# A change to a kernel

A Trainium2 kernel in raw Bass. Each change is traced through the code before it is run; then its result is given, and at the end why.

## The inputs

The reference program's inputs, by name, type and shape:

~~~text
x: float32 [4, 512, 128]
ctx_1024: float32 [4, 154, 128]
mask_SxS2_bk1: bool [512, 154]
mask_BxS2_bf0: bool [4, 154]
L0_attn_W_q: float32 [128, 128]
L0_attn_b_q: float32 [128]
L0_attn_W_k: float32 [128, 128]
L0_attn_b_k: float32 [128]
L0_attn_W_v: float32 [128, 128]
L0_attn_b_v: float32 [128]
L0_attn_W_o: float32 [128, 128]
L0_attn_b_o: float32 [128]
L0_xattn_Wq: float32 [128, 128]
L0_xattn_bq: float32 [128]
L0_xattn_Wk: float32 [128, 128]
L0_xattn_bk: float32 [128]
L0_xattn_Wv: float32 [128, 128]
L0_xattn_bv: float32 [128]
L0_xattn_Wo: float32 [128, 128]
L0_xattn_bo: float32 [128]
L0_ffn_Wg: float32 [8, 128]
L0_ffn_W1: float32 [8, 128, 512]
L0_ffn_b1: float32 [8, 512]
L0_ffn_W2: float32 [8, 512, 128]
L0_ffn_b2: float32 [8, 128]
L1_attn_Wq: float32 [128, 128]
L1_attn_bq: float32 [128]
L1_attn_Wk: float32 [128, 128]
L1_attn_bk: float32 [128]
L1_attn_Wv: float32 [128, 128]
L1_attn_bv: float32 [128]
L1_attn_Wo: float32 [128, 128]
L1_attn_bo: float32 [128]
L1_attn_rel_k: float32 [257, 8]
L1_attn_rel_v: float32 [257, 8]
L1_xattn_Wq: float32 [128, 128]
L1_xattn_bq: float32 [128]
L1_xattn_Wk: float32 [128, 128]
L1_xattn_bk: float32 [128]
L1_xattn_Wv: float32 [128, 128]
L1_xattn_bv: float32 [128]
L1_xattn_Wo: float32 [128, 128]
L1_xattn_bo: float32 [128]
L1_ffn_g1: float32 [128]
L1_ffn_g2: float32 [128]
L1_ffn_wq: float32 [128, 1024]
L1_ffn_wk: float32 [128, 256]
L1_ffn_wv: float32 [128, 256]
L1_ffn_wo: float32 [1024, 128]
L1_ffn_router_w: float32 [128, 8]
L1_ffn_router_b: float32 [8]
L1_ffn_w1: float32 [8, 128, 256]
L1_ffn_w2: float32 [8, 128, 256]
L1_ffn_w3: float32 [8, 256, 128]
~~~

## The kernel

This version passes the check below. Parts that the changes do not touch are left out, as marked.

~~~python
from contextlib import ExitStack
import concourse.bass as bass
from concourse import mybir
ALU = mybir.AluOpType
ACT = mybir.ActivationFunctionType
AX = mybir.AxisListType
F32 = mybir.dt.float32
BF16 = mybir.dt.bfloat16
P = 128
B = 4
S = 512
NT = S // P
H = 16
DK = P // H
KS = 154
KP = 160
# ... lines 17 to 19 left out
GR = P // NG4
KW = 256
MASKED = -1e30
# ... lines 23 to 25 left out
E1, HID1 = 8, 512
E2, HID2 = 8, 256
CAP = B * S // 8
NTT = B * NT
REGION = 2560
NS = NTT + E1 - 1
XROWS = E1 * REGION + 24 * P
NZ = -(-XROWS // P // 4 // 4)
NXB = 6
HQ, HKV, KD = 16, 4, 64
NG = HQ // HKV
NU = S // DK
# ... lines 38 to 46 left out
ROWB = ["A_bk", "A_bv", "A_bo", "B_bv", "B_bo", "D_bv", "D_bo", "E_bv", "E_bo", "F_g1", "F_g2", "G_rb", "rank", "index"]
# ... lines 48 to 50 left out
class Chain:
    def __init__(self, eng, sem, per_turn):
        self.eng, self.sem, self.per_turn = eng, sem, per_turn
# ... lines 54 to 56 left out
    def __call__(self, ins):
        self.n += 1
        ins.then_inc(self.sem, 1)
        self.eng.wait_ge(self.sem, self.base + self.n)
    def mark(self, ins):
        self.n += 1
        ins.then_inc(self.sem, 1)
        return self.n
    def wait(self, n):
        self.eng.wait_ge(self.sem, self.base + n)
    def end(self):
        assert self.n == self.per_turn, (self.n, self.per_turn)
def decoder(nc, t, out, last="G"):
# ... lines 70 to 72 left out
    with ctx:
        def sb(name, shape, dt=F32):
            return ctx.enter_context(nc.sbuf_tensor(name, shape, dt))
        def sem(name):
            return ctx.enter_context(nc.semaphore(name))
        ps = ctx.enter_context(nc.psum_tensor("ps", [P, 8, 512], F32))
# ... lines 79 to 84 left out
        row = {n: rowb[:, i, :] for i, n in enumerate(ROWB)}
        identb = sb("identb", [P, P], BF16)
        cpick = sb("cpick", [P, 2, P], BF16)
        cmask = sb("cmask", [P, 2, P], BF16)
# ... lines 89 to 96 left out
        xmask = sb("xmask", [P, 2, KW], BF16)
        amask = sb("amask", [P, NT, KW], BF16)
        kmask = sb("kmask", [P, B, KW], BF16)
        sel = sb("sel", [P, NPER, P], BF16)
        xmaskT = sb("xmaskT", [P, NPER, KP], BF16)
# ... lines 102 to 105 left out
        rk = sb("rk", [P, RKW])
        rkc = sb("rkc", [P, 2])
# ... lines 108 to 115 stand in the diff
        fwq, fwk = (a.rearrange("p (m n) -> p m n", m=2) for a in (fwq, fwk))
        fwo, gw3 = (a.rearrange("p (m n) -> p m n", n=P) for a in (fwo, gw3))
        gw1, gw2 = (a.rearrange("p (e n) -> p e n", e=E2) for a in (gw1, gw2))
# ... lines 119 to 121 left out
        gwr = sb("gwr", [P, E2])
# ... lines 123 to 140 left out
        slot4 = sb("slot4", [P, NTT], mybir.dt.int32)
        rows4 = sb("rows4", [P, NS], mybir.dt.int32)
        expert4 = sb("expert4", [P, NS], mybir.dt.int32)
        carry, csum, base8, ntile, tend, tcnt = (sb("c_" + n, [P, E1]) for n in ("carry", "sum", "base", "nt", "tend", "cnt"))
        before8 = sb("c_before", [P, E1, E1])
        s_e, s_n, s_row, s_t = (sb("c_s" + n, [P, NS]) for n in ("e", "n", "row", "t"))
# ... lines 147 to 150 left out
        def cut(n):
            used[0] += n
            assert used[0] <= ARENA, used[0]
            return arena[:, used[0] - n:used[0]]
# ... lines 155 to 167 stand in the diff
        DH = dict(A=(0, 0), B=(0, 1), C=(0, 2), E=(1, 0), F=(1, 1), G=(1, 2))
        s_aq, s_akv, s_aqr, s_akvr, s_akvp, s_abd, s_aout, s_aao, s_aT, s_aTc = map(sem, (
# ... lines 170 to 172 left out
        XA["B"] = XA["E"] = {n: sem(f"s_x_{n}") for n in (
                "kv", "kt", "vrep", "kbd", "vs", "qp", "qt", "mask", "sc", "top", "mt", "mT", "mTc", "st", "exp", "pv", "o")}
# ... lines 175 to 189 left out
        amask_in, kmask_in = (cut(NT * KS).bitcast(mybir.dt.int32).rearrange("p (t k) -> p t k", k=KS) for _ in range(2))
        causal_in = cut(4 * P).rearrange("p (a n) -> p a n", n=P)
        assert used[0] <= X_END
        used[0] = X_END + NT * P
        xmask_in = cut(2 * KP).rearrange("p (t k) -> p t k", k=KP)
# ... lines 195 to 210 left out
                ins = nc.tensor.transpose(ps[:, 0, i * P:(i + 1) * P], src[:, i, :], c["ident"])
            ins.then_inc(s["tr"], 1)
            pe.wait_ge(s["xT"], at + 1)
        def act_transpose(act, b, k):
            ph, at = turn(k, b)
            act.wait_ge(SH[ph]["tr"], at + 1)
            nc.scalar.copy(xnT[:, :], ps[:, 0, :]).then_inc(SH[ph]["xT"], 1)
        def dve_norm(dve, ch, b, k, keep=None, src=x, dst=xn):
# ... lines 219 to 260 left out
        def dve_residual(dve, ch, b, ph, g, src=x, dst=x):
# ... lines 262 to 265 left out
        def pe_A(pe, b):
            pe_X_context(pe, b, "B")
            pe_transpose(pe, b, "A")
            if b:
                pe.wait_ge(SC["seen"], b)
# ... lines 271 to 284 left out
            if b:
                pe.wait_ge(SC["slot"], b)
# ... lines 287 to 298 left out
        def act_A(act, b):
# ... lines 300 to 305 left out
            nc.scalar.copy(aoT[:, :], ps[:, 1, :]).then_inc(s_aTc, 1)
        def dve_A(dve, ch, b):
# ... lines 308 to 315 stand in the diff
            for z in range(2):
                dve.wait_ge(s_akv, b * NT + 2 * z + 2)
                o = ps[:, 2 + z, :].rearrange("p (a n) -> p a n", a=2)
                wide = lambda n: row[n].unsqueeze(1).to_broadcast([P, 2, P])
# ... lines 320 to 337 left out
            ch(nc.vector.reciprocal(TA["den"], TA["den"]))
            for i in range(NT):
                nc.vector.tensor_tensor(TA["ao"][:, i * P:(i + 1) * P].rearrange("p (h e) -> p h e", h=H),
                                        o[:, i, 0:P].rearrange("p (h e) -> p h e", h=H),
                                        den[:, i, :].unsqueeze(2).to_broadcast([P, H, DK]), ALU.mult).then_inc(s_aao, 1)
            nc.vector.tensor_tensor(bmask, amask[:, :, 0:KP], kmask[:, b:b + 1, 0:KP].to_broadcast([P, NT, KP]), ALU.min)\
                .then_inc(XA["B"]["mask"], 1)
            dve.wait_ge(XA["B"]["mask"], b + 1)
            ch(nc.vector.tensor_reduce(TX["open"], bmask[:, :, 0:KS], AX.X, ALU.max))
            ch(nc.vector.tensor_scalar(TX["gate"], TX["open"], MASKED / 2, None, ALU.is_gt))
            ch(nc.vector.reciprocal(TX["open"], TX["gate"]))
            ch(nc.vector.tensor_tensor(TX["gate"], TX["gate"], TX["open"], ALU.mult))
# ... lines 350 to 353 left out
        def pe_X_context(pe, b, k):
# ... lines 355 to 357 left out
            nc.tensor.matmul(ps[:, XBANK[k], 0:KP], w[k + "_k"], flat[:, 0:KP], start=True, stop=True).then_inc(s["kv"], 1)
# ... lines 359 to 362 left out
        def pe_X(pe, b, k):
# ... lines 364 to 366 left out
            mask = bmask if k == "B" else xmask
            pe.wait_ge(s["kbd"], both(k, b) + 1)
            pe.wait_ge(s["qt"], both(k, b) + 1)
            if k == "B":
                pe.wait_ge(s["mask"], both(k, b) + 1)
            def scores(n):
# ... lines 373 to 376 left out
                for g in range(NG4):
                    rows = slice(GR * g, GR * (g + 1))
# ... lines 379 to 387 left out
            def keys(j):
                for g in range(NG4):
# ... lines 390 to 392 left out
                    rows = slice(GR * g, GR * (g + 1))
                    nc.tensor.matmul(ps[:, n % 6, :], kbd[rows, j * P:(j + 1) * P], q_t[rows, :], start=True, stop=False,
                                     skip_group_check=True, tile_position=(GR * g, 0))
            def shift(j):
                for g in range(NG4):
                    rows = slice(GR * g, GR * (g + 1))
# ... lines 399 to 455 left out
        def act_X(act, b, k):
# ... lines 457 to 468 left out
            nc.scalar.copy(mT[:, :], ps[:, 4, :]).then_inc(s["mTc"], 1)
# ... lines 470 to 478 left out
        def dve_X_values(dve, b, k):
            s = XA[k]
            dve.wait_ge(s["kv"], both(k, b) * 2 + 2)
            nc.vector.tensor_tensor(TX["vrep"].rearrange("p (a n) -> p a n", a=NPER),
                                    ps[:, XBANK[k] + 1:XBANK[k] + 3, :].rearrange("p a n -> p (a n)")[:, 0:NPER * P]
                                    .rearrange("p (a n) -> p a n", a=NPER),
                                    row[k + "_bv"].unsqueeze(1).to_broadcast([P, NPER, P]), ALU.add).then_inc(s["vrep"], 1)
        def dve_X(dve, ch, b, k):
            s = XA[k]
# ... lines 488 to 493 stand in the diff
            for n in range(NXH):
                i, hp, bank = n // 2, n % 2, 4 * (n % 2)
                dve.wait_ge(s["sc"], both(k, b) * NXH + n + 1)
                nc.vector.tensor_reduce(top_x[:, i, :, 2 * hp:2 * hp + 2],
                                        ps[:, bank:bank + NG4, 0:2 * KP].rearrange("p g (h k) -> p g h k", h=2)[:, :, :, 0:KS],
                                        AX.X, ALU.max).then_inc(s["top"], 1)
# ... lines 500 to 524 left out
        def pool_X(pool, b, k):
            s = XA[k]
            pool.wait_ge(s["kt"], both(k, b) + 1)
            nc.gpsimd.tensor_tensor(kbd.rearrange("p (h k) -> p h k", h=HG), TX["kt"].unsqueeze(1).to_broadcast([P, HG, KP]),
                                    m4.unsqueeze(2).to_broadcast([P, HG, KP]), ALU.mult).then_inc(s["kbd"], 1)
# ... lines 530 to 537 left out
        def dve_first(ch, logits, best, oh, done=None, then=None):
# ... lines 539 to 546 left out
        SC = {n: sem("s_c_" + n) for n in ("gate", "seen", "oh", "rank", "slot", "zero", "sent", "count", "table", "w1", "tx", "xt", "h", "hs",
                                           "y", "yb")}
        SC_ld = [sem("s_c_ld%d" % i) for i in range(NXB)]
        SC_st = [sem("s_c_st%d" % i) for i in range(4)]
        SC_yg = [sem("s_c_yg%d" % i) for i in range(B)]
# ... lines 552 to 559 left out
        xs_d = nc.dram_tensor("xs_d", (XROWS, P), F32, kind="Internal").ap()
        mine = lambda a, b: a[:, b * NT:(b + 1) * NT]
        def pe_C_gate(pe, b):
# ... lines 563 to 565 left out
                                       start=True, stop=True)
            ins.then_inc(SC["gate"], 1)
# ... lines 568 to 574 stand in the diff
                    ins = nc.tensor.matmul(ps[:, 2 + j, i * P:(i + 1) * P], amask[:, i, at:at + P], identb[:, :],
                                           start=True, stop=True)
                ins.then_inc(s_flip, 1)
            for j in range(NPER):
                at = j * P % KP
                nc.tensor.matmul(ps[:, j // 4, j % 4 * P:j % 4 * P + P], selw[:, j, :], identb[:, :], start=True, stop=True)
                o = ps[:, 7, j * KP:(j + 1) * KP] if j < 3 else ps[:, 1, P + (j - 3) * KP:P + (j - 2) * KP]
                nc.tensor.matmul(o[:, 0:P], xmask[:, 0, at:at + P], identb[:, :], start=True, stop=True)
# ... lines 583 to 587 left out
        def act_masks(act):
            for j in (0, 2, 4):
                act.wait_ge(s_flip, j + 1)
                nc.scalar.copy(amaskT[:, j, :], ps[:, 2 + j, :]).then_inc(s_flipped, 1)
            act.wait_ge(s_flip, NPER + 1)
            nc.scalar.copy(sel[:, 0:4, :].rearrange("p a n -> p (a n)"), ps[:, 0, :]).then_inc(s_flipped, 1)
        def dve_masks(dve):
# ... lines 595 to 598 left out
            nc.vector.tensor_copy(sel[:, 4, :], ps[:, 1, 0:P]).then_inc(s_flipped, 1)
            flat = xmaskT[:, :, :].rearrange("p j n -> p (j n)")
# ... lines 601 to 619 stand in the diff
            act_transpose(act, b, "C")
        def dve_C_gate(dve, ch, b):
            dve_norm(dve, ch, b, "C", src=own_x(b), dst=own_xn(b))
        def dve_C_choose(dve, ch, b):
            dve.wait_ge(SC["gate"], b + 1)
            nc.vector.tensor_copy(clog, ps[:, 1, 0:NT * E1].rearrange("p (i e) -> p i e", i=NT)).then_inc(SC["seen"], 1)
            dve.wait_ge(SC["seen"], b + 1)
            dve_first(ch, clog, gs["m1"], mine(oh4, b), lambda ins: ins.then_inc(SC["oh"], 1))
        def pe_C_rank(pe, b):
            pe.wait_ge(SC["oh"], b + 1)
            if b:
                pe.wait_ge(SC["slot"], b)
            rank = ps[:, 7, 0:NT * E1]
            nc.tensor.matmul(rank, c["tri"], mine(oh4, b).rearrange("p i e -> p (i e)"), start=True, stop=False, skip_group_check=True)
# ... lines 634 to 640 left out
            ins.then_inc(SC["rank"], 1)
        def dve_C_slot(dve, ch, b):
            dve.wait_ge(SC["oh"], b + 1)
            ch(nc.vector.tensor_reduce(csum[:, :], mine(oh4, b).rearrange("p i e -> p e i"), AX.X, ALU.add))
            dve.wait_ge(SC["rank"], b + 1)
# ... lines 646 to 653 left out
            nc.vector.tensor_copy(mine(slot4, b), gs["top"][:, :]).then_inc(SC["slot"], 1)
        def pool_C_send(pool, b):
            pool.wait_ge(SC["slot"], b + 1)
            if b == 0:
                pool.wait_ge(SC["zero"], 16 * 4)
            for n in range(b * NT, (b + 1) * NT):
                nc.gpsimd.indirect_dma_start(xs_d, bass.IndirectOffsetOnAxis(ap=slot4[:, n:n + 1], axis=0), XN4[:, n, :], None)\
                    .then_inc(SC["sent"], 16)
        def pe_C(pe):
            pe_C_rank(pe, B - 1)
            pe.wait_ge(SC["slot"], B)
            nc.tensor.matmul(ps[:, 0, 0:E1], c["ones"], carry[:, :], start=True, stop=True).then_inc(SC["count"], 1)
            pe.wait_ge(SC["table"], 1)
            def flip(s):
                pe.wait_ge(SC_ld[s % NXB], 16 * (s // NXB + 1))
                if s >= 2:
                    pe.wait_ge(SC["xt"], s - 1)
                nc.tensor.transpose(ps[:, s % 2, 0:P], XB[s % NXB], c["ident"]).then_inc(SC["tx"], 1)
            def hidden(s):
                e = nc.tensor.value_load(expert4[0:1, s:s + 1], min_val=0, max_val=E1 - 1)
                pe.wait_ge(SC["w1"], s + 1)
# ... lines 675 to 712 left out
        def dve_tiles(ch, done):
            V = nc.vector
            index = row["index"]
# ... lines 716 to 734 left out
        def dve_C(dve, ch):
# ... lines 736 to 739 left out
            dve_tiles(ch, SC["table"])
            dve.wait_ge(SC["table"], 1)
            def copy(s):
                dve.wait_ge(SC["tx"], s + 1)
                if s >= 2:
                    dve.wait_ge(SC["h"], s - 1)
                V.tensor_copy(TC[f"xT{s % 2}"], ps[:, s % 2, 0:P]).then_inc(SC["xt"], 1)
            copy(0)
            copy(1)
            for s in range(NS):
# ... lines 750 to 753 left out
                if s >= 4:
                    dve.wait_ge(SC_st[s % 4], 16 * (s // 4))
                V.tensor_tensor(TC[f"y{s % 4}"], ps[:, 4 + s % 2, 0:P], b2all[:, bass.ds(e, 1), :].rearrange("p o n -> p (o n)"),
                                ALU.add).then_inc(SC["yb"], 1)
        def dve_C_add(dve, ch, b):
            dve.wait_ge(SC_yg[b], 16 * NT)
# ... lines 760 to 762 left out
        def sp_C(sp):
            sp.wait_ge(SC["sent"], 16 * NTT)
            sp.wait_ge(SC["table"], 1)
            def load(s):
                r = sp.value_load(rows4[0:1, s:s + 1], min_val=0, max_val=XROWS - P)
                if s >= NXB:
                    sp.wait_ge(SC["tx"], s - NXB + 1)
                sp.dma_start(XB[s % NXB], xs_d[bass.ds(r, P), :]).then_inc(SC_ld[s % NXB], 16)
            for s in range(NXB):
                load(s)
            for s in range(NS):
                r = sp.value_load(rows4[0:1, s:s + 1], min_val=0, max_val=XROWS - P)
                sp.wait_ge(SC["yb"], s + 1)
                sp.dma_start(xs_d[bass.ds(r, P), :], TC[f"y{s % 4}"]).then_inc(SC_st[s % 4], 16)
                if s + NXB < NS:
                    load(s + NXB)
        def pool_C(pool):
            pool.wait_ge(SC["table"], 1)
            for s in range(NS):
# ... lines 782 to 784 left out
                nc.gpsimd.tensor_copy(TC[f"w{s % 2}"], cw1[:, bass.ds(e, 1), :].rearrange("p o n -> p (o n)")).then_inc(SC["w1"], 1)
            for z in range(4):
                pool.wait_ge(SC_st[z], 16 * len(range(z, NS, 4)))
            for n in range(NTT):
                nc.gpsimd.indirect_dma_start(YG[:, n, :], None, xs_d, bass.IndirectOffsetOnAxis(ap=slot4[:, n:n + 1], axis=0))\
                    .then_inc(SC_yg[n // NT], 16)
        SDq = [sem("s_d_ldq%d" % i) for i in range(2)]
        SD = {n: sem("s_d_" + n) for n in ("qsp", "ldk", "ldv", "kp", "kt", "qt", "v", "spill", "ld", "a", "rk", "rv", "sc", "max", "exp", "t", "pta",
                                           "ptv", "pv", "oex", "sum", "rin", "ee", "r", "yn", "y2", "yst", "ao", "at")}
        used[0] = 0
        NW = NU // 4
        QD = NU // 2
# ... lines 797 to 804 stand in the diff
        KT, VT = (tmp[:, :], q_t[:, :]), (xnT[:, :], xn[:, :, :].rearrange("p i n -> p (i n)"))
        QO = x[:, :, :].rearrange("p i n -> p (i n)")
# ... lines 807 to 814 left out
        q_s, k_s, v_s, x_s, y1_s, y2_s = (nc.dram_tensor(n, (B, P, S), F32, kind="Internal").ap()
                                          for n in ("q_s", "k_s", "v_s", "x_s", "y1_s", "y2_s"))
# ... lines 817 to 906 left out
        def sp_D_other(sp, b, g, halves=(0, 1)):
# ... lines 908 to 933 left out
        def pe_D(pe):
            def scores(Q):
# ... lines 936 to 951 left out
                for par in range(2):
                    for z in range(2):
# ... lines 954 to 956 left out
                        r0 = k0 - 8 * u + (RK0 if z == 0 else P)
# ... lines 958 to 966 left out
                    ins = nc.tensor.transpose(ps[:, TB[j % 2], i * P:(i + 1) * P], PB[k % 6][:, i * P:(i + 1) * P], c["ident"])
# ... lines 968 to 1045 left out
        def act_D(act):
# ... lines 1047 to 1053 left out
            def copy(k):
                Q, j = k // 4, k % 4
                act.wait_ge(SD["t"], k + 1)
                if Q >= 2:
                    act.wait_ge(SD["pv"], 4 * (Q - 1))
                if Q == 0:
                    act.wait_ge(SD["spill"], 48 * B)
                nc.scalar.copy(PT[:, Q % 2, j, :], ps[:, TB[0], :]).then_inc(SD["pta"], 1)
# ... lines 1062 to 1080 left out
        def dve_D(dve):
# ... lines 1082 to 1086 left out
            def copy(k):
                Q, j = k // 4, k % 4
                dve.wait_ge(SD["t"], k + 1)
                if Q >= 2:
                    dve.wait_ge(SD["pv"], 4 * (Q - 1))
                nc.vector.tensor_copy(PT[:, Q % 2, j, :], ps[:, TB[1], :]).then_inc(SD["ptv"], 1)
            def pick(Q):
# ... lines 1094 to 1209 left out
        own4, other4, x4 = (rv[:, i * B * S:(i + 1) * B * S] for i in range(3))
# ... lines 1211 to 1352 left out
        def act_F(act, b):
# ... lines 1354 to 1367 left out
            def copy(n, h):
                wd = (unit(n)[1] + 1) * P
                act.wait_ge(SF["t"], b * 2 * NUF + 2 * n + h + 1)
                if n == 0 and h == 0:
                    act.wait_ge(SF["qr"], b * NTQ + NTQ)
                if n >= 2:
                    act.wait_ge(SF["pv"], b * 2 * NUF + 2 * (n - 1))
                nc.scalar.copy(PTF[n % 2][h][:, 0:wd], ps[:, FTB[h], 0:wd]).then_inc(SF["ptc"], 1)
# ... lines 1376 to 1444 left out
        def pool_F(pool, b):
            for a in range(NTQ):
# ... lines 1447 to 1463 stand in the diff
            pe_transpose(pe, b, "G", yn4(b))
            for i in range(NT):
                ins = nc.tensor.matmul(ps[:, 7, i * E2:(i + 1) * E2], xnT[:, i * P:(i + 1) * P], gwr[:, :],
                                       start=True, stop=True)
            ins.then_inc(SG["gate"], 1)
# ... lines 1469 to 1471 left out
        def act_G_second(act, b):
            act.wait_ge(SG["d"], b + 1)
            nc.scalar.activation(gs["e2"][:, :], gs["t1"][:, :], ACT.Exp).then_inc(SG["e2"], 1)
        def dve_G_gate(dve, ch, b):
# ... lines 1476 to 1478 left out
            dve.wait_ge(SG["gate"], b + 1)
# ... lines 1480 to 1485 left out
            dve_first(ch, junk, gs["m2"], ohk[:, :, 1, :], lambda ins: ins.then_inc(SG["oh"], 1),
                      lambda: V.tensor_tensor(gs["t1"][:, :], gs["m2"][:, :], gs["m1"][:, :], ALU.subtract).then_inc(SG["d"], 1))
        def pe_G_count(pe, b):
            pe.wait_ge(SG["oh"], b + 1)
            if b:
                pe.wait_ge(SG["pick"], b)
            cum = ps[:, 7, 64:64 + NT * CE]
            nc.tensor.matmul(cum, c["tri"], TG["oh"], start=True, stop=False, skip_group_check=True)
# ... lines 1494 to 1500 left out
            ins.then_inc(SG["cum"], 1)
        def dve_G_seen(dve, b):
            dve.wait_ge(SG["cum"], b + 1)
            nc.vector.tensor_copy(TG["cum"], ps[:, 7, 64:64 + NT * CE]).then_inc(SG["seen"], 1)
        def dve_G_pick(dve, ch, b):
            V = nc.vector
            lg, oh1, oh2, pos, junk = (gt[n][:, :, :] for n in ("logit", "oh1", "oh2", "pos", "junk"))
            S_ = {n: a[:, :] for n, a in gs.items()}
            ohk = TG["oh"].rearrange("p (i k e) -> p i k e", i=NT, k=2)
            cum = TG["cum"].rearrange("p (i k e) -> p i k e", i=NT, k=2)
            dve.wait_ge(SG["e2"], b + 1)
# ... lines 1512 to 1514 left out
            dve.wait_ge(SG["seen"], b + 1)
# ... lines 1516 to 1520 left out
            idx = row["index"][:, 0:E2].unsqueeze(1).to_broadcast([P, NT, E2])
            V.tensor_reduce(S_["t1"], oh1, AX.X, ALU.add)
            V.tensor_reduce(S_["t2"], oh2, AX.X, ALU.add)
            V.tensor_tensor(pos, oh1, idx, ALU.mult)
            ch(V.tensor_tensor(lg, oh2, idx, ALU.mult))
            V.tensor_reduce(S_["a1"], pos, AX.X, ALU.add)
            V.tensor_reduce(S_["a2"], lg, AX.X, ALU.add)
            V.tensor_tensor(S_["cy"], S_["s1"], S_["t1"], ALU.mult)
            ch(V.tensor_tensor(S_["cz"], S_["s2"], S_["t2"], ALU.mult))
# ... lines 1530 to 1536 stand in the diff
                ins = V.scalar_tensor_tensor(xo4(b)[:, i, :], yn4(b)[:, i, :], gs["cz"][:, i:i + 1], xo4(b)[:, i, :], ALU.mult, ALU.add)
            ch(ins)
        GB = 5
        def pe_G_rank(pe, b):
            pe.wait_ge(SG["pick"], b + 1)
            if b:
                pe.wait_ge(SG["slot"], b)
            rank = ps[:, GB, 0:NT * E2]
            nc.tensor.matmul(rank, c["tri"], mine(oh4, b).rearrange("p i e -> p (i e)"), start=True, stop=False, skip_group_check=True)
# ... lines 1546 to 1552 left out
            ins.then_inc(SG["rank"], 1)
        def dve_G_slot(dve, ch, b):
            pos = gt["pos"][:, :, :]
            ch(nc.vector.tensor_reduce(csum[:, :], mine(oh4, b).rearrange("p i e -> p e i"), AX.X, ALU.add))
            dve.wait_ge(SG["rank"], b + 1)
# ... lines 1558 to 1561 left out
            ch(nc.vector.tensor_tensor(pos, ps[:, GB, 0:NT * E2].rearrange("p (i e) -> p i e", i=NT),
                                       base8[:, :].unsqueeze(1).to_broadcast([P, NT, E2]), ALU.add))
            ch(nc.vector.tensor_tensor(pos, pos, mine(oh4, b), ALU.mult))
            ch(nc.vector.tensor_reduce(gs["top"][:, :], pos, AX.X, ALU.add))
# ... lines 1566 to 1574 stand in the diff
            pe.wait_ge(SG["table"], 1)
            def flip(s):
# ... lines 1577 to 1583 stand in the diff
                pe.wait_ge(SC["xt"], NS + s + 1)
                if s >= 2:
                    pe.wait_ge(SG["p"], s - 1)
                for j in range(2 * NC2):
                    ins = nc.tensor.matmul(ps[:, 2 + j // NC2 + 2 * (s % 2), j % NC2 * P:j % NC2 * P + P],
                                           TG[f"w{s % 2}"][:, j * P:(j + 1) * P], TG[f"xT{s % 2}"], start=True, stop=True)
                ins.then_inc(SC["h"], 1)
                return e
            def result(s, e):
                pe.wait_ge(SC["hs"], NS * NC1 + s + 1)
                if s >= 2:
                    pe.wait_ge(SC["yb"], NS + s - 1)
# ... lines 1596 to 1609 left out
        def act_G(act):
            nc.scalar.activation(warm[:, 19:20], c["ones"][:, 0:1], ACT.Gelu)
            def linear(s):
                act.wait_ge(SC["h"], NS + s + 1)
# ... lines 1614 to 1619 stand in the diff
                if s >= 2:
                    act.wait_ge(SC["y"], NS + s - 1)
# ... lines 1622 to 1627 stand in the diff
            dve_tiles(ch, SG["table"])
            def copy(s):
                dve.wait_ge(SC["tx"], NS + s + 1)
                if s >= 2:
                    dve.wait_ge(SC["h"], NS + s - 1)
                V.tensor_copy(TG[f"xT{s % 2}"], ps[:, s % 2, 0:P]).then_inc(SC["xt"], 1)
            def product(s):
# ... lines 1635 to 1637 left out
                dve.wait_ge(SG["a"], s + 1)
                V.tensor_tensor(TG[f"p{s % 2}"], ps[:, 2 + 2 * (s % 2), 0:HID2], TG[f"a{s % 2}"], ALU.mult).then_inc(SG["p"], 1)
            copy(0)
            copy(1)
            product(0)
            for s in range(NS):
                if s + 2 < NS:
                    copy(s + 2)
                if s + 1 < NS:
                    product(s + 1)
# ... lines 1648 to 1689 stand in the diff
                  ["fwq", "fwk", "fwv", "fwo", "gwr", "gw1", "gw2", "gw3"]]
        CAUSAL_IN = {f"causal{h}{z}": (HALVES[h], HALVES[z], slice(z, 4, 2)) for h in range(2) for z in range(2)}
        GROUPS[1] += list(CAUSAL_IN)
        NR = ROWB.index("B_bo") + 1
        HEAD_IN = dict(rowb_a=t["rowb"][0:NR].unsqueeze(0).to_broadcast([P, NR, P]),
# ... lines 1695 to 1697 left out
                       xmask_in=t["xmask_in"][:, 0:2, :])
# ... lines 1699 to 1708 left out
        def _(sp):
# ... lines 1710 to 1716 left out
            def load_group(names, landed):
                for name in names:
# ... lines 1719 to 1731 left out
                    sp.dma_start(dst[tuple(slice(None) for _ in dst.shape)], src).then_inc(landed, 16)
# ... lines 1733 to 1737 left out
            for z in range(4):
                zero = xs_d.rearrange("(p r) d -> p (r d)", p=P).rearrange("p (r d) -> p r d", d=S)
                sp.dma_start(zero[:, z * NZ:min((z + 1) * NZ, XROWS // P // 4), :],
                             onehot[:, :, :].rearrange("p i n -> p (i n)").unsqueeze(1)
                             .to_broadcast([P, min((z + 1) * NZ, XROWS // P // 4) - z * NZ, S])).then_inc(SC["zero"], 16)
# ... lines 1743 to 1756 left out
            sp.dma_start(rot[:, :, :], t["rot"]).then_inc(s_const[4], 16)
            for b in range(B):
                sp_D1(sp, b)
            for b in range(B - 1):
# ... lines 1761 to 1770 stand in the diff
            pe.wait_ge(s_prep, 1)
            for b in range(B):
# ... lines 1773 to 1777 left out
                if b == 0:
                    pe.wait_ge(s_const[2], 16 * len(GROUPS[2]))
                pe_C_gate(pe, b)
            pe_C(pe)
            for b in range(B):
                pe_D0(pe, b)
# ... lines 1784 to 1789 stand in the diff
                pe_F(pe, b)
                pe_G_gate(pe, b)
# ... lines 1792 to 1795 left out
        def _(act):
            act.wait_ge(s_const[0], 16 * len(GROUPS[0]))
# ... lines 1798 to 1805 left out
            act.wait_ge(s_const[3], 16 * len(GROUPS[3]))
# ... lines 1807 to 1815 left out
        def _(dve):
            dve.wait_ge(s_const[0], 16 * len(GROUPS[0]))
            nc.vector.tensor_copy(identb[:, :], c["ident"]).then_inc(s_prep, 1)
            dve.wait_ge(s_zero, 1)
            nc.vector.tensor_reduce(m4, c["block"].rearrange("p (g h d) -> p h g d", g=4, h=4)[:, :, :, 0], AX.X, ALU.add)\
                .then_inc(s_prep, 1)
            nc.vector.tensor_reduce(m8, c["block"].rearrange("p (z i d) -> p i z d", z=2, i=DK)[:, :, :, 0], AX.X, ALU.add)\
                .then_inc(s_prep, 1)
            ch = Chain(dve, SH[0]["ch"], 0)
            ch.turn(0)
            for b in range(B):
# ... lines 1827 to 1830 left out
                if b == 0:
                    dve.wait_ge(s_const[1], 16 * len(GROUPS[1]))
                    ch(nc.vector.tensor_scalar(base8[:, :], row["index"][:, 0:E1], float(REGION), 1.0, ALU.mult, ALU.subtract))
                    ch(nc.vector.tensor_tensor(before8[:, :, :], row["index"][:, 0:E1].unsqueeze(2).to_broadcast([P, E1, E1]),
                                               row["index"][:, 0:E1].unsqueeze(1).to_broadcast([P, E1, E1]), ALU.is_ge))
            dve.wait_ge(s_const[2], 16 * len(GROUPS[2]))
# ... lines 1837 to 1839 left out
            dve.wait_ge(s_const[3], 16 * len(GROUPS[3]))
            for z in range(2):
# ... lines 1842 to 1853 stand in the diff
                dve_F(dve, ch, b)
                dve_G_gate(dve, ch, b)
# ... lines 1856 to 1860 left out
        def _(pool):
            pool.wait_ge(s_const[0], 16 * len(GROUPS[0]))
            nc.gpsimd.memset(onehot[:, :, :], 0.0)
            nc.gpsimd.memset(ohsum[:, :], 0.0).then_inc(s_zero, 1)
# ... lines 1865 to 1871 stand in the diff
                                              vmask[:, :, 0:GR:DK].unsqueeze(2).to_broadcast([P, NPER, NG4, HG]), ALU.subtract)
            ins.then_inc(s_zero, 1)
            pool.wait_ge(s_prep, 3)
            for b in range(B):
# ... lines 1876 to 1878 left out
                if 1 <= b <= 2:
                    pool.wait_ge(s_const[3], 16 * len(GROUPS[3]))
                    pool.wait_ge(XA["B"]["mt"], b + 1)
                    part = rv[:, (b - 1) * RVZ:b * RVZ].rearrange("p (t d) -> p t d", d=DK)
                    nc.gpsimd.tensor_tensor(part, part, rvc[:, b - 1, :].unsqueeze(1).to_broadcast([P, RKW, DK]), ALU.subtract)\
# ... lines 1884 to 1889 stand in the diff
                pool_X(pool, b, "E")
                if b:
# ... lines 1892 to 1894 left out
            pool_G(pool)
# ... lines 1896 to 1923 left out
    vec.update(F_g1=g["L1_ffn_g1"], F_g2=g["L1_ffn_g2"], G_rb=rb, rank=(E1 - r).astype(f), index=r.astype(f))
# ... lines 1925 to 1991 left out
~~~

## The check

Each version is built for the chip and then run in the instruction-level simulator with its race detector on. The run must end, and the outputs must be finite and agree with the reference within bounds. A version can fail by a data race, a semaphore race, a deadlock, NaN or inf, wrong values, a read of memory that it has not written, or a refusal by the build. The simulator fills memory that was never written with NaN and refuses most reads of bytes that still belong to an earlier tile.

## Change 1, to the kernel above

~~~diff
--- before.py
+++ after.py
@@ -108,8 +108,9 @@
         rvc = sb("rvc", [P, 2, DK])
         rv = sb("rv", [P, RVS * DK])
         cwg = sb("cwg", [P, E1])
-        cw1 = sb("cw1", [P, E1, HID1])
-        cw2 = sb("cw2", [P, E1 * HID1 // P, P])
+        cw = sb("cw", [P, 2 * E1 * HID1])
+        cw1 = cw[:, 0:E1 * HID1].rearrange("p (e n) -> p e n", e=E1)
+        cw2 = cw[:, E1 * HID1:2 * E1 * HID1].rearrange("p (m n) -> p m n", n=P)
         LATE = [2 * HQ * KD, 2 * HKV * KD, HKV * KD, HQ * KD // P * P, E2 * HID2, E2 * HID2, E2 * HID2 // P * P]
         late = sb("late", [P, sum(LATE)])
         fwq, fwk, fwv, fwo, gw1, gw2, gw3 = (late[:, sum(LATE[:i]):sum(LATE[:i + 1])] for i in range(len(LATE)))
@@ -155,13 +156,12 @@
         b2all = arena[:, ARENA - E1 * P:ARENA].rearrange("p (e n) -> p e n", e=E1)
         s_const = [sem("s_const%d" % i) for i in range(5)]
         s_prep = sem("s_prep")
+        s_mask = sem("s_mask")
         s_zero = sem("s_zero")
         s_own = sem("s_own")
         s_flip = sem("s_flip")
         s_flipped = sem("s_flipped")
         SH = [{n: sem(f"s_{n}{i}") for n in ("x", "ctx", "xn", "var", "root", "tr", "xT", "ch", "wo")} for i in range(2)]
-        s_store = sem("s_store")
-        s_xout = sem("s_xout")
         NLN = (3, NX3)
         NNORM = (3, [0, 1, 3, 4][NX3])
         NWO = (2, 1 + (NX3 > 0))
@@ -308,8 +308,6 @@
             dve_norm(dve, ch, b, "A", src=xin)
             if b:
                 dve_C_choose(dve, ch, b - 1)
-            else:
-                dve_prepare(dve)
             dve_X_values(dve, b, "B")
             v1 = TA["v1"].rearrange("p (a n) -> p a n", a=NT)
             nc.vector.memset(v1[:, :, P:AW], 1.0)
@@ -488,6 +486,7 @@
             y = own_x(b) if k == "B" else x
             dve_norm(dve, ch, b, k, src=y)
             if k == "B" and b == 0:
+                dve_prepare(dve)
                 dve_masks(dve)
             if k == "E" and b:
                 dve_G_seen(dve, b - 1)
@@ -568,7 +567,7 @@
         def pe_masks(pe):
             pe.wait_ge(SH[0]["xn"], turn("B", 0)[1] * NT + 1)
             pe.wait_ge(s_zero, 2)
-            pe.wait_ge(s_prep, 4)
+            pe.wait_ge(s_mask, 1)
             for j in range(NPER):
                 at = j * P % KP
                 for i in range(NT):
@@ -601,19 +600,21 @@
             nc.vector.tensor_copy(flat[:, 0:3 * KP], ps[:, 7, 0:3 * KP]).then_inc(s_flipped, 1)
             nc.vector.tensor_copy(flat[:, 3 * KP:5 * KP], ps[:, 1, P:P + 2 * KP]).then_inc(s_flipped, 1)
             nc.vector.tensor_copy(kcol[:, :, :].rearrange("p b j -> p (b j)"), ps[:, 1, 480:480 + B * NPER]).then_inc(s_flipped, 1)
+        def pool_prepare(pool):
+            pool.wait_ge(s_const[1], 16 * len(GROUPS[1]))
+            nc.gpsimd.tensor_copy(xmask[:, :, 0:KP], xmask_in)
+            nc.gpsimd.tensor_copy(xmask[:, :, KP:KW], xmask_in[:, :, 0:KW - KP])
+            for mask, given in ((amask, amask_in), (kmask, kmask_in)):
+                nc.gpsimd.memset(mask[:, :, KS:KP], MASKED)
+                nc.gpsimd.tensor_scalar(mask[:, :, 0:KS], given[:, :, :], MASKED, None, ALU.mult)
+                ins = nc.gpsimd.tensor_scalar(mask[:, :, KP:KW], given[:, :, 0:KW - KP], MASKED, None, ALU.mult)
+            ins.then_inc(s_mask, 1)
+            nc.gpsimd.tensor_copy(cpick[:, :, :], causal_in[:, 0:2, :])
+            nc.gpsimd.tensor_copy(cmask[:, :, :], causal_in[:, 2:4, :]).then_inc(s_mask, 1)
         def dve_prepare(dve):
             dve.wait_ge(s_const[1], 16 * len(GROUPS[1]))
-            nc.vector.tensor_copy(xmask[:, :, 0:KP], xmask_in)
-            nc.vector.tensor_copy(xmask[:, :, KP:KW], xmask_in[:, :, 0:KW - KP])
-            for mask, given in ((amask, amask_in), (kmask, kmask_in)):
-                nc.vector.memset(mask[:, :, KS:KP], MASKED)
-                nc.vector.tensor_scalar(mask[:, :, 0:KS], given[:, :, :], MASKED, None, ALU.mult)
-                ins = nc.vector.tensor_scalar(mask[:, :, KP:KW], given[:, :, 0:KW - KP], MASKED, None, ALU.mult)
-            ins.then_inc(s_prep, 1)
-            nc.vector.tensor_copy(cpick[:, :, :], causal_in[:, 0:2, :])
-            nc.vector.tensor_copy(cmask[:, :, :], causal_in[:, 2:4, :])
             nc.vector.tensor_reduce(pcol[:, :], vmask[:, :, :], AX.X, ALU.max).then_inc(s_prep, 1)
-            dve.wait_ge(s_prep, 5)
+            dve.wait_ge(s_prep, 4)
             nc.vector.tensor_scalar(pcol[:, :], pcol[:, :], 1.0, -MASKED, ALU.subtract, ALU.mult).then_inc(s_prep, 1)
         def act_C_gate(act, b):
             act_root(act, b, "C")
@@ -797,8 +798,8 @@
         GW = P // 4
         PT = cut(2 * 4 * S).rearrange("p (q j n) -> p q j n", q=2, j=4)
         ALL = [cut(2 * QD * GW).rearrange("p (z u h i) -> p z u h i", z=2, u=QD, h=4) for _ in range(2)]
-        AI = [a.rearrange("p (u n) -> p u n", u=QD) for a in (cw1[:, :, :].rearrange("p e n -> p (e n)"),
-                                                            cw2[:, :, :].rearrange("p e n -> p (e n)"))]
+        AI = [a.rearrange("p (u n) -> p u n", u=QD) for a in (cw[:, 0:E1 * HID1],
+                                                            cw[:, E1 * HID1:2 * E1 * HID1])]
         yraw = cut(2 * S)
         PB = [cut(S) for _ in range(4)] + [rot[:, 3, :], aoT[:, :]]
         E1R, E2R = rot[:, 0, :], rot[:, 1:3, :].rearrange("p a n -> p (a n)")
@@ -1447,17 +1448,22 @@
                 pool.wait_ge(SF["qm"], b * 2 * NTQ + 2 * a + 2)
                 nc.gpsimd.tensor_tensor(TF["q%d" % a], TF["t%d" % (a % 2)], TF["u%d" % (a % 2)], ALU.add)\
                     .then_inc(SF["qr"], 1)
-        SG = {n: sem("s_g_" + n) for n in ("gate", "d", "e2", "oh", "cum", "seen", "pick", "rank", "slot", "count", "table", "a", "p")}
+        SG = {n: sem("s_g_" + n) for n in ("gate", "d", "e2", "oh", "cum", "seen", "pick", "rank", "slot", "count", "table", "a", "p", "zero", "idx")}
         ld_c, st_c = ([len(range(z, NS, n)) for z in range(n)] for n in (NXB, 4))
         NC2 = HID2 // P
         used[0] = 0
-        XBG = [cut(P) for _ in range(NXB)]
+        GW4 = 2 * P + 2
+        G4 = cw[:, 0:NTT * GW4].rearrange("p (t n) -> p t n", n=GW4)
+        XBG = [cut(GW4) for _ in range(NXB)]
+        g_p = sb("g_p", [P, 1])
+        gidx = sb("g_idx", [P, 4], mybir.dt.int32)
+        gs_d = nc.dram_tensor("gs_d", (XROWS, GW4), F32, kind="Internal").ap()
+        out_rows = out.rearrange("b s d -> (b s) d")
         TG = dict(**{f"xT{z}": cut(P) for z in range(2)}, **{f"w{z}": cut(2 * HID2) for z in range(2)},
                   **{n + str(z): cut(HID2) for n in "aph" for z in range(2)}, **{f"y{z}": cut(P) for z in range(4)})
         TG.update(oh=sb("g_oh", [P, NT * 2 * E2])[:, :], cum=sb("g_cum", [P, NT * 2 * E2])[:, :], sum=sb("g_sum", [P, 2 * E2])[:, :])
-        cy4 = sb("g_cy", [P, NTT])
-        tiles_of = lambda a, b: a[:, b * S:(b + 1) * S].rearrange("p (i n) -> p i n", i=NT)
-        yn4, xo4, yg4 = (lambda b, a=a: tiles_of(a, b) for a in (own4, x4, other4))
+        yn4, xo4 = (lambda b, k=k: G4[:, b * NT:(b + 1) * NT, k * P:(k + 1) * P] for k in range(2))
+        cy4 = lambda b: G4[:, b * NT:(b + 1) * NT, 2 * P]
         gw12 = late[:, sum(LATE[:4]):sum(LATE[:6])].rearrange("p (m e n) -> p m e n", m=2, e=E2)
         CE = 2 * E2
         def pe_G_gate(pe, b):
@@ -1530,7 +1536,7 @@
             V.tensor_tensor(S_["a1"], S_["a1"], S_["a2"], ALU.max)
             V.tensor_tensor(S_["m1"], S_["s1"], S_["cy"], ALU.subtract)
             V.tensor_tensor(S_["m2"], S_["s2"], S_["cz"], ALU.subtract)
-            ch(V.tensor_tensor(mine(cy4, b), S_["cy"], S_["cz"], ALU.add))
+            ch(V.tensor_tensor(cy4(b), S_["cy"], S_["cz"], ALU.add))
             ch(V.tensor_tensor(S_["cz"], S_["m1"], S_["m2"], ALU.add))
             V.tensor_tensor(mine(oh4, b), idx, S_["a1"].unsqueeze(2).to_broadcast([P, NT, E2]), ALU.is_equal).then_inc(SG["pick"], 1)
             for i in range(NT):
@@ -1566,9 +1572,11 @@
             nc.vector.tensor_copy(mine(slot4, b), gs["top"][:, :]).then_inc(SG["slot"], 1)
         def pool_G_send(pool, b):
             pool.wait_ge(SG["slot"], b + 1)
-            for n in range(NT):
-                nc.gpsimd.indirect_dma_start(xs_d, bass.IndirectOffsetOnAxis(ap=slot4[:, b * NT + n:b * NT + n + 1], axis=0),
-                                             yn4(b)[:, n, :], None).then_inc(SC["sent"], 16)
+            if b == 0:
+                pool.wait_ge(SG["zero"], 16 * 4)
+            for n in range(b * NT, b * NT + NT):
+                nc.gpsimd.indirect_dma_start(gs_d, bass.IndirectOffsetOnAxis(ap=slot4[:, n:n + 1], axis=0),
+                                             G4[:, n, :], None).then_inc(SC["sent"], 16)
         def pe_G(pe):
             pe.wait_ge(SG["slot"], B)
             nc.tensor.matmul(ps[:, 0, 0:E2], c["ones"], carry[:, :], start=True, stop=True).then_inc(SG["count"], 1)
@@ -1577,7 +1585,7 @@
                 pe.wait_ge(SC_ld[s % NXB], 16 * (ld_c[s % NXB] + s // NXB + 1))
                 if s >= 2:
                     pe.wait_ge(SC["xt"], NS + s - 1)
-                nc.tensor.transpose(ps[:, s % 2, 0:P], XBG[s % NXB], c["ident"]).then_inc(SC["tx"], 1)
+                nc.tensor.transpose(ps[:, s % 2, 0:P], XBG[s % NXB][:, 0:P], c["ident"]).then_inc(SC["tx"], 1)
             def hidden(s):
                 e = nc.tensor.value_load(expert4[0:1, s:s + 1], min_val=0, max_val=E2 - 1)
                 pe.wait_ge(SC["w1"], NS + s + 1)
@@ -1614,6 +1622,15 @@
                 if s >= 2:
                     act.wait_ge(SG["p"], s - 1)
                 nc.scalar.copy(TG[f"a{s % 2}"], ps[:, 3 + 2 * (s % 2), 0:HID2]).then_inc(SG["a"], 1)
+            def weights(s):
+                e = act.value_load(expert4[0:1, s:s + 1], min_val=0, max_val=E2 - 1)
+                if s >= 2:
+                    act.wait_ge(SC["h"], NS + s - 1)
+                nc.scalar.copy(TG[f"w{s % 2}"].rearrange("p (m n) -> p m n", m=2),
+                               gw12[:, :, bass.ds(e, 1), :].rearrange("p m o n -> p m (o n)")).then_inc(SC["w1"], 1)
+            act.wait_ge(SG["table"], 1)
+            weights(0)
+            weights(1)
             linear(0)
             for s in range(NS):
                 act.wait_ge(SG["p"], s + 1)
@@ -1622,6 +1639,8 @@
                 nc.scalar.activation(TG[f"h{s % 2}"], TG[f"p{s % 2}"], ACT.Gelu).then_inc(SC["hs"], 1)
                 if s + 1 < NS:
                     linear(s + 1)
+                if s + 2 < NS:
+                    weights(s + 2)
         def dve_G(dve, ch):
             V = nc.vector
             dve.wait_ge(SG["count"], 1)
@@ -1648,42 +1667,39 @@
                 dve.wait_ge(SC["y"], NS + s + 1)
                 if s >= 4:
                     dve.wait_ge(SC_st[s % 4], 16 * (st_c[s % 4] + s // 4))
-                V.tensor_copy(TG[f"y{s % 4}"], ps[:, 6 + s % 2, 0:P]).then_inc(SC["yb"], 1)
-            for b in range(B):
-                dve.wait_ge(SC_yg[b], 2 * 16 * NT)
-                for i in range(NT):
-                    ins = V.scalar_tensor_tensor(xo4(b)[:, i, :], yg4(b)[:, i, :], cy4[:, b * NT + i:b * NT + i + 1], xo4(b)[:, i, :],
-                                                 ALU.mult, ALU.add)
-                ins.then_inc(s_xout, 1)
+                V.scalar_tensor_tensor(TG[f"y{s % 4}"], ps[:, 6 + s % 2, 0:P], XBG[s % NXB][:, 2 * P:2 * P + 1],
+                                       XBG[s % NXB][:, P:2 * P], ALU.mult, ALU.add).then_inc(SC["yb"], 1)
         def sp_G(sp):
             sp.wait_ge(SC["sent"], 2 * 16 * NTT)
             sp.wait_ge(SG["table"], 1)
-            def load(s):
+            for s in range(NS):
                 r = sp.value_load(rows4[0:1, s:s + 1], min_val=0, max_val=XROWS - P)
                 if s >= NXB:
-                    sp.wait_ge(SC["tx"], NS + s - NXB + 1)
-                sp.dma_start(XBG[s % NXB], xs_d[bass.ds(r, P), :]).then_inc(SC_ld[s % NXB], 16)
-            for s in range(NXB):
-                load(s)
+                    sp.wait_ge(SC["yb"], NS + s - NXB + 1)
+                    sp.wait_ge(SG["idx"], s - NXB + 1)
+                sp.dma_start(XBG[s % NXB], gs_d[bass.ds(r, P), :]).then_inc(SC_ld[s % NXB], 16)
+            for z in range(4):
+                sp.wait_ge(SC_st[z], 16 * 2 * st_c[z])
+        def pool_G_zero(pool):
+            zero = kmask[:, :, :].rearrange("p b n -> p (b n)").bitcast(F32)[:, 0:GW4]
+            nc.gpsimd.memset(zero, 0.0).then_inc(s_own, 1)
+            pool.wait_ge(s_own, 2)
+            rows = gs_d.rearrange("(p r) d -> p r d", p=P)
+            for z in range(4):
+                r0, r1 = z * XROWS // P // 4, (z + 1) * XROWS // P // 4
+                nc.gpsimd.dma_start(rows[:, r0:r1, :], zero.unsqueeze(1).to_broadcast([P, r1 - r0, GW4])).then_inc(SG["zero"], 16)
+        def pool_G(pool):
             for s in range(NS):
-                r = sp.value_load(rows4[0:1, s:s + 1], min_val=0, max_val=XROWS - P)
-                sp.wait_ge(SC["yb"], NS + s + 1)
-                sp.dma_start(xs_d[bass.ds(r, P), :], TG[f"y{s % 4}"]).then_inc(SC_st[s % 4], 16)
-                if s + NXB < NS:
-                    load(s + NXB)
-        def pool_G(pool):
-            pool.wait_ge(SG["table"], 1)
-            for s in range(NS):
-                e = nc.gpsimd.value_load(expert4[0:1, s:s + 1], min_val=0, max_val=E2 - 1)
-                if s >= 2:
-                    pool.wait_ge(SC["h"], NS + s - 1)
-                nc.gpsimd.tensor_copy(TG[f"w{s % 2}"].rearrange("p (m n) -> p m n", m=2),
-                                      gw12[:, :, bass.ds(e, 1), :].rearrange("p m o n -> p m (o n)")).then_inc(SC["w1"], 1)
-            for z in range(4):
-                pool.wait_ge(SC_st[z], 16 * 2 * st_c[z])
-            for n in range(NTT):
-                nc.gpsimd.indirect_dma_start(yg4(n // NT)[:, n % NT, :], None, xs_d,
-                                             bass.IndirectOffsetOnAxis(ap=slot4[:, n:n + 1], axis=0)).then_inc(SC_yg[n // NT], 16)
+                pool.wait_ge(SC_ld[s % NXB], 16 * (ld_c[s % NXB] + s // NXB + 1))
+                if s >= 4:
+                    pool.wait_ge(SC_st[s % 4], 16 * (st_c[s % 4] + s // 4))
+                nc.gpsimd.tensor_scalar(gidx[:, s % 4:s % 4 + 1], XBG[s % NXB][:, 2 * P + 1:GW4], 2.0 * B * S, None, ALU.add)\
+                    .then_inc(SG["idx"], 1)
+                pool.wait_ge(SG["idx"], s + 1)
+                pool.wait_ge(SC["yb"], NS + s + 1)
+                nc.gpsimd.indirect_dma_start(out_rows, bass.IndirectOffsetOnAxis(ap=gidx[:, s % 4:s % 4 + 1], axis=0),
+                                             TG[f"y{s % 4}"], None, bounds_check=B * S - 1, oob_is_err=False)\
+                    .then_inc(SC_st[s % 4], 16)
         block = ctx.enter_context(nc.Block())
         GROUPS = [["sqc_a", "sqw_a", "sqc_b", "sqw_b", "rowb_a", "colb", "dec_row", "dec_col"],
                   ["vmask", "amask_in", "kmask_in", "xmask_in", "rowb_b"], ["sqw_c", "cwg", "cw1", "cw2", "b2all"], ["rmask", "rk0", "rk1", "rkc0", "rkc1", "rv0", "rv1", "rvc"],
@@ -1761,10 +1777,6 @@
                 sp.wait_ge(XA["E"]["kv"], (B + b) * 2 + 2)
                 load_ctx(b + 1, 1)
             sp_G(sp)
-            for b in range(B):
-                sp.wait_ge(s_xout, b + 1)
-                sp.dma_start(out[b:b + 1].rearrange("o (t p) d -> p (o t) d", p=P), xo4(b)).then_inc(s_store, 16)
-            sp.wait_ge(s_store, B * 16)
         @block.tensor
         def _(pe):
             pe.wait_ge(s_const[0], 16 * len(GROUPS[0]))
@@ -1784,6 +1796,7 @@
             pe.wait_ge(SD["rk"], 2)
             pe_D(pe)
             pe.wait_ge(s_const[4], 16 * (len(GROUPS[4]) + 1))
+            pe.wait_ge(s_mask, 2)
             for b in range(B):
                 pe_D1(pe, b)
                 pe_X(pe, b, "E")
@@ -1842,12 +1855,15 @@
                 half = slice(64 * z, 64 * z + 64)
                 nc.vector.tensor_tensor(rvd[half, :], rvc[half, z, :], rmask[half, 0:64:DK], ALU.mult).then_inc(s_prep, 1)
                 nc.vector.tensor_scalar(rk[half, :], rk[half, :], rkc[half, z:z + 1], None, ALU.subtract).then_inc(SD["rk"], 1)
-            dve.wait_ge(s_prep, 8)
+            dve.wait_ge(s_prep, 7)
             nc.vector.tensor_reduce(rvcol[:, 0:1], rvd, AX.X, ALU.add).then_inc(s_prep, 1)
             dve_D(dve)
             dve.wait_ge(s_const[4], 16 * (len(GROUPS[4]) + 1))
             ch = Chain(dve, SH[1]["ch"], 0)
             ch.turn(0)
+            ch(nc.vector.tensor_reduce(g_p[:, 0:1], c["tri"], AX.X, ALU.add))
+            ch(nc.vector.tensor_scalar(g_p[:, 0:1], g_p[:, 0:1], -1.0, float(P - 2 * B * S), ALU.mult, ALU.add))
+            ch(nc.vector.tensor_scalar(G4[:, :, 2 * P + 1], row["index"][:, 0:NTT], float(P), g_p[:, 0:1], ALU.mult, ALU.add))
             for b in range(B):
                 dve_D1(dve, ch, b)
                 dve_X(dve, ch, b, "E")
@@ -1865,7 +1881,7 @@
             nc.gpsimd.memset(selw, 0.0)
             nc.gpsimd.memset(mt[:, :, :], 0.0).then_inc(s_own, 1)
             pool.wait_ge(s_own, 1)
-            pool.wait_ge(s_const[1], 16 * len(GROUPS[1]))
+            pool_prepare(pool)
             for z in range(2):
                 ins = nc.gpsimd.tensor_tensor(selw.rearrange("p j (g n) -> p j g n", g=NG4)[:, :, :, z * HG:(z + 1) * HG],
                                               onehot[:, 0:NG4, 0:HG].unsqueeze(1).to_broadcast([P, NPER, NG4, HG]),
@@ -1884,6 +1900,7 @@
                         .then_inc(SD["rv"], 1)
             pool_C_send(pool, B - 1)
             pool_C(pool)
+            pool_G_zero(pool)
             pool_D(pool)
             for b in range(B):
                 pool_D1(pool, b)
~~~

### Trace

1. The hunks in order.
 - cw1 and cw2 become views of one `cw` tensor.
 - `s_mask` is added; `s_store` and `s_xout` are dropped.
 - `dve_prepare` moves from dve_A to dve_X (k "B", b 0).
 - pe_masks waits `s_mask` 1 in place of `s_prep` 4.
 - `pool_prepare` takes over xmask, amask, kmask, cpick and cmask; DVE keeps pcol.
 - AI is sliced from `cw`.
 - New G4 (in `cw`), wider XBG, g_p, gidx, gs_d and out_rows; yn4, xo4 and cy4 become views of G4.
 - The G scatter goes to gs_d after `SG["zero"]`.
 - flip takes columns 0:P; ACT takes over the `weights` copies.
 - dve_G applies cy and xo; sp_G only loads; Pool zeroes gs_d and scatters to `out`.
 - The sp output stores go; PE waits `s_mask` 2 before D1; one `s_prep` threshold goes 8 to 7; DVE builds the index column; Pool calls `pool_prepare` and `pool_G_zero`.

2. `cw` sizes. It holds 2·8·512 = 8192 words, equal to the old pair, and the halves are 4096 each. G4 is 16·258 = 4128 words, so it crosses into the second half by 32 words. AI is dead by then if phase D has ended. DVE writes G4 after dve_D and after `s_const[4]`, whose rot load overwrites E1R in `rot`. The waits before that load are left out.

3. Index arithmetic. Is the inclusive `tri` row sum P − p? base8 carries a −1, so tri counts inclusively and row p sums to 128 − p. g_p becomes p − 128 + 128 − 4096 = p − 4096. The column is 128n + p − 4096, and adding 2·4·512 = 4096 gives 128n + p, the token row. A zeroed row yields 4096, above the bound 2047, and is dropped. The three steps go through `ch`, which waits after each.

4. gs_d zeroing. XROWS = 23552, 184 rows per partition, 46 per z: 0–46, 46–92, 92–138, 138–184. The whole tensor is covered. The source is kmask, 4·256 bf16 = 512 fp32 words against 258 used. kmask readers in A and the PE flips precede `SC["table"]`, which pool_C waited on. The memset reaches `s_own` 2 and the DMA issue waits for 2; sends wait `SG["zero"]` 64.

5. G pipeline counters. Load s = 6 waits yb ≥ NS+1 and idx ≥ 1, so tile 0 of XBG is free: DVE's read precedes yb 0, Pool's read precedes idx 0, and PE's transpose precedes y 0. Pool at s = 4 waits `SC_st[0]` for tile 0 before reusing gidx column 0; DVE waits the same count before rewriting y0. At s = 22 Pool waits the store of tile 18. At the end sp waits 16·2·st_c[z], covering the scatters. No two increments of one `SC_st` are in flight together.

6. ACT weights. weights(0) and weights(1) follow `SG["table"]`; weights(s+2) waits h ≥ NS+s+1, so tile s has been consumed. linear(s+1), just before it, already waits for h of tile s+1, which needs w1 of tile s+1 only. For s = 22 nothing is issued. No cycle appears, and w1 counts stay at one per tile. The dve_G operand is legal: one PSUM tensor, one SBUF tensor and an SBUF pointer scalar.

7. Arena: XBG 6·258 = 1548 words plus TG 3328 gives 4876. D alone cuts more than 11000 from the same arena, so it fits.

8. `s_prep` counts. DVE adds identb 1, m4 2, m8 3, pcol reduce 4; `dve.wait_ge(s_prep, 4)` suits the reread of pcol, then 5. The two rvd increments give 7, matching the new wait. pe_masks now relies on `s_mask` 1 for amask, kmask and xmask, incremented on the last kmask op. Pool program order alone does not join the Q7 cores across partitions, by the GPSIMD page of the Trainium skill, but these ops are per-partition, so each core's earlier share precedes its later one.

9. Moved producers: who reads amask and kmask, under what wait? PE in pe_masks waits `s_mask` 1. DVE reads both in dve_A: `nc.vector.tensor_tensor(bmask, amask[:, :, 0:KP], kmask[:, b:b + 1, 0:KP]...)`. Before the change, `dve_prepare(dve)` ran earlier in the same dve_A at b = 0 on the same engine, and it also held DVE's wait for `s_const[1]`. Both are gone from that point. At b = 0 dve_prepare now runs in dve_X, after dve_A, and it waits only for `s_const[1]`, not for `s_mask`. No DVE line in the diff waits on `s_mask`, and unchanged hidden lines cannot name a new semaphore.

10. Could an older semaphore order Pool before that DVE read? Pool's sequence is the memsets with `s_zero` 1, then selw and mt with `s_own` 1, then pool_prepare, then selw with `s_zero` 2, then a wait for `s_prep` 3, then the batch loop. DVE waits `s_zero` 1 only, which precedes pool_prepare. `s_zero` 2 is waited in pe_masks, which itself first needs an xn increment of turn B, coming from the dve_norm in dve_X, after dve_A. Pool's later `kbd` feeds pe_X, also later for b = 0.

11. Could phase A contain a Pool stage, such as `s_abd`, between k·v and the output? Its input is the matmul product in PSUM, and the PSUM page of the Trainium skill states that GpSimd cannot touch PSUM, so Pool is an unlikely producer. The printed A functions are for PE, ACT and DVE. The hidden lines of A would have to carry such a path, and nothing printed suggests one. So Pool's writes of amask and kmask and DVE's bmask read at b = 0 are unordered. The engines run independently, as the architecture page says.

12. Which symptom comes first? Pool's mask work is a few small ops after the `s_const[1]` loads, while DVE must first pass the norm, the k/v matmuls and the attention chain. Pool probably writes first, so the values may be right, and the detector sees two unordered accesses. If the loads were late, the read would meet unwritten bytes instead, which is less likely.

13. Weighing: the G rework closes on its printed counts. The masks are the weak place: an unordered write and read in the first batch, present on every schedule. The forecast is a data race on amask/kmask, with an unwritten read as the less likely form.

Verdict before the run: it fails with a data race (chance of passing: 7 in 100).

### Result

The version failed with a data race.

~~~text
RaceCondition: Single-core race (core 0)
READ(amask) without proper synchronization with prior op WRITE(amask) which is Pool instruction #11, but this READ is only synchronized with Pool instructions through #6.
Prior Instruction I-26553 :  PL Memset out=[dt.bfloat16@amask_set+154:[[1024, 128], [256, 4], [1, 6]]] mode=Const constant=61770 
Current Instruction I-21287 : DVE TensorTensor out=[dt.bfloat16@arena_set+4160:[[22592, 128], [1, 640]]] in=[dt.bfloat16@amask_set:[[1024, 128], [256, 4], [1, 160]], dt.bfloat16@kmask_set:[[1024, 128], [0, 4], [1, 160]]] op=AluOpType.min  update:S[s_x_mask]++1
~~~

## Trying a fix

Step 9 found this fault: DVE's `bmask` read of `amask` is ordered only through Pool instruction #6, while the memset in `pool_prepare` is #11. A DVE wait on `s_mask` is needed; at the old `dve_prepare` point it also protects the arena inputs from later DVE writes.

~~~diff
--- before.py
+++ after.py
@@ -309,4 +309,6 @@
             if b:
                 dve_C_choose(dve, ch, b - 1)
+            else:
+                dve.wait_ge(s_mask, 2)
             dve_X_values(dve, b, "B")
             v1 = TA["v1"].rearrange("p (a n) -> p a n", a=NT)
~~~

Count 2 follows all of Pool's mask writes and arena input reads, so the `bmask` read is ordered in every batch. Pool reaches both increments after `s_const[1]` and its own memsets, with no DVE work needed, so no cycle should form. The remaining risk is a later fault that the first race hid: reuse of `cw`, the wider `XBG`, or the scatters to `out`. The printed counts for these close. Chance of passing: 72 in 100.

The patched version stopped with an error in the simulator.

~~~text
RuntimeError: Attempt to update semaphore #178 s_c_st0 in software dma but it must start at 0 and instead its value is 96
~~~

### A second try, on top of the first

The first fault no longer shows; another, which it hid, stops the run. The message says that a software DMA needs semaphore `s_c_st0` at 0 and found 96. In phase C `sp_C` issues the stores on `SC_st[s % 4]`; NS is 23, so index 0 takes tiles 0, 4, ..., 20, six stores of 16, which is 96. The change moved the G stores from sp to `nc.gpsimd.indirect_dma_start` but kept `.then_inc(SC_st[s % 4], 16)`, whose semaphores hardware DMAs had already raised. The repair can supply four semaphores that only Pool's DMAs raise. `SC_yg` fits: only `pool_C` gathers raised it in print, NT each, and the change dropped its G use. Its base is 16·NT, so all G waits take NT in place of `st_c`. Four new semaphores would press on the limit of semaphores.

~~~diff
--- before.py
+++ after.py
@@ -1669,5 +1669,5 @@
                 dve.wait_ge(SC["y"], NS + s + 1)
                 if s >= 4:
-                    dve.wait_ge(SC_st[s % 4], 16 * (st_c[s % 4] + s // 4))
+                    dve.wait_ge(SC_yg[s % 4], 16 * (NT + s // 4))
                 V.scalar_tensor_tensor(TG[f"y{s % 4}"], ps[:, 6 + s % 2, 0:P], XBG[s % NXB][:, 2 * P:2 * P + 1],
                                        XBG[s % NXB][:, P:2 * P], ALU.mult, ALU.add).then_inc(SC["yb"], 1)
@@ -1682,5 +1682,5 @@
                 sp.dma_start(XBG[s % NXB], gs_d[bass.ds(r, P), :]).then_inc(SC_ld[s % NXB], 16)
             for z in range(4):
-                sp.wait_ge(SC_st[z], 16 * 2 * st_c[z])
+                sp.wait_ge(SC_yg[z], 16 * (NT + st_c[z]))
         def pool_G_zero(pool):
             zero = kmask[:, :, :].rearrange("p b n -> p (b n)").bitcast(F32)[:, 0:GW4]
@@ -1695,5 +1695,5 @@
                 pool.wait_ge(SC_ld[s % NXB], 16 * (ld_c[s % NXB] + s // NXB + 1))
                 if s >= 4:
-                    pool.wait_ge(SC_st[s % 4], 16 * (st_c[s % 4] + s // 4))
+                    pool.wait_ge(SC_yg[s % 4], 16 * (NT + s // 4))
                 nc.gpsimd.tensor_scalar(gidx[:, s % 4:s % 4 + 1], XBG[s % NXB][:, 2 * P + 1:GW4], 2.0 * B * S, None, ALU.add)\
                     .then_inc(SG["idx"], 1)
@@ -1702,5 +1702,5 @@
                 nc.gpsimd.indirect_dma_start(out_rows, bass.IndirectOffsetOnAxis(ap=gidx[:, s % 4:s % 4 + 1], axis=0),
                                              TG[f"y{s % 4}"], None, bounds_check=B * S - 1, oob_is_err=False)\
-                    .then_inc(SC_st[s % 4], 16)
+                    .then_inc(SC_yg[s % 4], 16)
         block = ctx.enter_context(nc.Block())
         GROUPS = [["sqc_a", "sqw_a", "sqc_b", "sqw_b", "rowb_a", "colb", "dec_row", "dec_col"],
~~~

Each `SC_yg` stands at 64 after the C gathers, so the waits at s = 4 ask for 80, which the scatter of tile s − 4 supplies; the last waits ask for 160, 160, 160 and 144. `SC_yg` passed with Pool DMAs in both phases before the change. `SC["sent"]` is Pool's alone and `SG["zero"]` starts at 0. Remaining risks are a race or wrong values in the scatters to `out`, not yet shown by a run. Chance of passing: 77 in 100.

The patched version passed the check.

The run confirms the mask wait and the move to `SC_yg`; it was not made on a chip. Both faults are cured, with more order than the mask race needs: count 1 directly before the `bmask` read would do, so overlap with Pool's mask work and causal copies is lost. The arena protection, like the pressure on the limit of semaphores, guesses at left-out lines.

## Why change 1 failed

Engines run in parallel and are ordered only by semaphores. Before the change, program order on DVE and its wait for `s_prep` 5 inside `dve_prepare` protected the `bmask` read. A chip would be exposed to stale or unwritten masks; how often is not run.

The second fault has its own rule: the DMA page of the Trainium skill wants a dedicated semaphore for DMA, at 0 at its first DMA use. The message asks for that 0 at the first software DMA on the semaphore; what a chip does with a count of 96 was not run. Before the change sp issued the stores of both phases, so `SC_st` never passed from hardware to software DMAs.

The trace in hindsight. Step 9 decided the race, though its words that `dve_prepare` "waits only for `s_const[1]`" leave out the wait for `s_prep` 4, which counts DVE's own work and orders nothing on Pool. Step 10 rightly ruled out `s_zero`. Step 11 guessed about left-out phase A lines; the first message settles that no path through them covers the write. Step 12's likely order, Pool first, is the order of that run, which does not settle the order on a chip.

Step 5 counted the `SC_st` thresholds, and step 13 took the G rework as closed on them. Neither asked which kind of DMA had raised those semaphores in phase C, and that was the second fault. Step 2 left the rot-load waits open and step 3 inferred the layout of `tri`; the patched version met no failure there, which does not settle the waits for a chip.

To carry over. When the writes of a buffer move to another engine, list every reader of that buffer, including the old writer's own engine, and check that the first read of each is ordered after the new writer's completion, by a wait of its own or through a chain of waits. When a DMA moves from a hardware queue to Pool, check also that its completion semaphore stands at 0 at its first use there.
